# Hand-over from the expert-FFN context phase to the first token loads of the routing phase (sync engine's start condition)

A Trainium2 kernel in raw Bass, reviewed for correctness before it was run.

## The reference

~~~python
import numpy as np
import jax
import jax.numpy as jnp
def _softmax(x, axis=-1):
    return jax.nn.softmax(x, axis=axis)
def _gelu(x):
    return jax.nn.gelu(x, approximate=True)
def _silu(x):
    return jax.nn.silu(x)
def _sigmoid(x):
    return jax.nn.sigmoid(x)
def _layernorm(x, axis=-1, eps=1e-05):
    m = jnp.mean(x, axis=axis, keepdims=True)
    v = jnp.var(x, axis=axis, keepdims=True)
    return (x - m) / jnp.sqrt(v + eps)
def _scatter_add(tgt, idx, src, axis=0):
    return tgt.at[idx].add(src)
def _segment_sum(src, seg, n):
    return jax.ops.segment_sum(src, seg, n)
kernel_name = 'mk_xattn_ffn_d1_seqx_r4_61affb'
def setup_inputs(seed: int=0):
    np.random.seed(seed)
    _w = jnp.asarray
    def _rec_inputs():
        import jax
        import jax.numpy as jnp
        _rk = jax.random.key(seed)
        x = -0.000125 + 0.9999 * jax.random.normal(jax.random.fold_in(_rk, 1), (4, 512, 512), jnp.float32)
        _lenS = 512 - jax.random.randint(jax.random.fold_in(_rk, 7), (4,), 0, max(1, 512 // 4) + 1, jnp.int32)
        _lenS2 = 512 - jax.random.randint(jax.random.fold_in(_rk, 8), (4,), 0, max(1, 512 // 4) + 1, jnp.int32)
        itok_BxS_13_99985 = jax.random.randint(jax.random.fold_in(_rk, 11), (4, 512), 13, 99986, jnp.int32)
        _ctx_2048P = jax.random.normal(jax.random.fold_in(_rk, 12), (4, 16, 512), jnp.float32)
        _ctx_2048c = jax.random.dirichlet(jax.random.fold_in(_rk, 512), 0.3 * jnp.ones((16,), jnp.float32), (4, 512))
        _ctx_2048t = jnp.einsum('bsk,bkd->bsd', _ctx_2048c, _ctx_2048P)
        _ctx_2048t = _ctx_2048t * jax.lax.rsqrt(jnp.mean(jnp.square(_ctx_2048t)) + 1e-12) * 0.953939
        ctx_2048 = 6.82029e-06 + 0.0200006 * (_ctx_2048t + 0.3 * jax.random.normal(jax.random.fold_in(_rk, 612), (4, 512, 512), jnp.float32))
        return (x, itok_BxS_13_99985, ctx_2048)
    x, itok_BxS_13_99985, ctx_2048 = _rec_inputs()
    def _L0_xattn_setup():
        import jax, jax.numpy as jnp
        import numpy as np
        B, S, D = (4, 1024, 512)
        E = 4
        F = 2048 // E
        VOCAB = 25000
        key = jax.random.key(seed)
        k1, k2, k3, k4, k5 = jax.random.split(key, 5)
        hidden_states = jax.random.normal(k1, (B, S, D), dtype=jnp.float32)
        token_ids = jax.random.randint(k2, (B, S), 0, VOCAB, dtype=jnp.int64)
        Wg = jax.random.normal(k3, (E, F, D), dtype=jnp.float32) * 0.02
        Wu = jax.random.normal(k4, (E, F, D), dtype=jnp.float32) * 0.02
        Wd = jax.random.normal(k5, (E, D, F), dtype=jnp.float32) * 0.02
        return {'hidden_states': hidden_states, 'token_ids': token_ids, 'Wg': Wg, 'Wu': Wu, 'Wd': Wd}
    _L0_xattn_all = _L0_xattn_setup()
    _L0_xattn_in = {k: v for k, v in _L0_xattn_all.items() if k in ()}
    del _L0_xattn_all
    def _L0_ffn_setup():
        import jax, jax.numpy as jnp
        import numpy as np
        H = 512
        I = 256
        E = 32
        K = 4
        N_SHARED = 1
        EPS = 1e-06
        def _rmsnorm(x, w, eps=EPS):
            var = jnp.mean(jnp.square(x), axis=-1, keepdims=True)
            return x * jax.lax.rsqrt(var + eps) * w
        def _moe_core(x, gate_w, w13, w2):
            T = x.shape[0]
            N = T * K
            C = 2 * N // E
            logits = jnp.einsum('th,eh->te', x.astype(jnp.float32), gate_w.astype(jnp.float32))
            scores = jax.nn.softmax(logits, axis=-1)
            topk_w, topk_ids = jax.lax.top_k(scores, K)
            topk_w = topk_w / jnp.sum(topk_w, axis=-1, keepdims=True)
            flat_ids = topk_ids.reshape(-1)
            flat_w = topk_w.reshape(-1)
            order = jnp.argsort(flat_ids)
            sorted_eid = flat_ids[order]
            tok = order // K
            counts = jnp.zeros((E,), jnp.int32).at[flat_ids].add(1)
            starts = jnp.cumsum(counts) - counts
            pos = jnp.arange(N) - starts[sorted_eid]
            buf = jnp.zeros((E, C, x.shape[1]), x.dtype).at[sorted_eid, pos].set(x[tok], mode='drop')
            gu = jnp.einsum('ech,ehf->ecf', buf, w13)
            g, u = jnp.split(gu, 2, axis=-1)
            act = jax.nn.silu(g) * u
            eo = jnp.einsum('eci,eih->ech', act, w2)
            out_slots = eo[sorted_eid, pos]
            routed = jnp.zeros_like(x).at[tok].add(out_slots * flat_w[order][:, None])
            return routed
        key = jax.random.key(seed)
        ks = jax.random.split(key, 8)
        s = 1.0 / np.sqrt(H)
        si = 1.0 / np.sqrt(I)
        return {'hidden_states': jax.random.normal(ks[0], (1, 1024, H), jnp.float32), 'norm_w': jnp.ones((H,), jnp.float32), 'gate_w': jax.random.normal(ks[1], (E, H), jnp.float32) * s, 'w13': jax.random.normal(ks[2], (E, H, 2 * I), jnp.float32) * s, 'w2': jax.random.normal(ks[3], (E, I, H), jnp.float32) * si, 'shared_gate_w': jax.random.normal(ks[4], (H, I * N_SHARED), jnp.float32) * s, 'shared_up_w': jax.random.normal(ks[5], (H, I * N_SHARED), jnp.float32) * s, 'shared_down_w': jax.random.normal(ks[6], (I * N_SHARED, H), jnp.float32) * si}
    _L0_ffn_all = _L0_ffn_setup()
    _L0_ffn_in = {k: v for k, v in _L0_ffn_all.items() if k in ('norm_w', 'gate_w', 'w13', 'w2', 'shared_gate_w', 'shared_up_w', 'shared_down_w')}
    del _L0_ffn_all
    return {'x': x, 'itok_BxS_13_99985': itok_BxS_13_99985, 'ctx_2048': ctx_2048, 'L0_ffn_norm_w': _L0_ffn_in['norm_w'], 'L0_ffn_gate_w': _L0_ffn_in['gate_w'], 'L0_ffn_w13': _L0_ffn_in['w13'], 'L0_ffn_w2': _L0_ffn_in['w2'], 'L0_ffn_shared_gate_w': _L0_ffn_in['shared_gate_w'], 'L0_ffn_shared_up_w': _L0_ffn_in['shared_up_w'], 'L0_ffn_shared_down_w': _L0_ffn_in['shared_down_w']}
def reference(x, itok_BxS_13_99985, ctx_2048, L0_ffn_norm_w, L0_ffn_gate_w, L0_ffn_w13, L0_ffn_w2, L0_ffn_shared_gate_w, L0_ffn_shared_up_w, L0_ffn_shared_down_w):
    import jax
    import jax.numpy as jnp
    def _L0_xattn_ref(hidden_states, token_ids, Wg, Wu, Wd):
        import jax, jax.numpy as jnp
        import numpy as np
        B, S, D = (4, 1024, 512)
        E = 4
        F = 2048 // E
        VOCAB = 25000
        tokens_per_expert = VOCAB // E
        tid = jnp.clip(token_ids, 0, VOCAB - 1)
        expert_ids = jnp.minimum(tid // tokens_per_expert, E - 1)
        out = jnp.zeros_like(hidden_states)
        for e in range(E):
            g = jax.nn.silu(jnp.einsum('bsd,fd->bsf', hidden_states, Wg[e]))
            u = jnp.einsum('bsd,fd->bsf', hidden_states, Wu[e])
            y = jnp.einsum('bsf,df->bsd', g * u, Wd[e])
            out = jnp.where((expert_ids == e)[..., None], y, out)
        return out
    def _L0_ffn_ref(hidden_states, norm_w, gate_w, w13, w2, shared_gate_w, shared_up_w, shared_down_w):
        import jax, jax.numpy as jnp
        import numpy as np
        H = 512
        I = 256
        E = 32
        K = 4
        N_SHARED = 1
        EPS = 1e-06
        def _rmsnorm(x, w, eps=EPS):
            var = jnp.mean(jnp.square(x), axis=-1, keepdims=True)
            return x * jax.lax.rsqrt(var + eps) * w
        def _moe_core(x, gate_w, w13, w2):
            T = x.shape[0]
            N = T * K
            C = 2 * N // E
            logits = jnp.einsum('th,eh->te', x.astype(jnp.float32), gate_w.astype(jnp.float32))
            scores = jax.nn.softmax(logits, axis=-1)
            topk_w, topk_ids = jax.lax.top_k(scores, K)
            topk_w = topk_w / jnp.sum(topk_w, axis=-1, keepdims=True)
            flat_ids = topk_ids.reshape(-1)
            flat_w = topk_w.reshape(-1)
            order = jnp.argsort(flat_ids)
            sorted_eid = flat_ids[order]
            tok = order // K
            counts = jnp.zeros((E,), jnp.int32).at[flat_ids].add(1)
            starts = jnp.cumsum(counts) - counts
            pos = jnp.arange(N) - starts[sorted_eid]
            buf = jnp.zeros((E, C, x.shape[1]), x.dtype).at[sorted_eid, pos].set(x[tok], mode='drop')
            gu = jnp.einsum('ech,ehf->ecf', buf, w13)
            g, u = jnp.split(gu, 2, axis=-1)
            act = jax.nn.silu(g) * u
            eo = jnp.einsum('eci,eih->ech', act, w2)
            out_slots = eo[sorted_eid, pos]
            routed = jnp.zeros_like(x).at[tok].add(out_slots * flat_w[order][:, None])
            return routed
        B, S, Hd = hidden_states.shape
        residual = hidden_states
        h = _rmsnorm(hidden_states, norm_w)
        x = h.reshape(-1, Hd)
        routed = _moe_core(x, gate_w, w13, w2)
        shared = jax.nn.silu(x @ shared_gate_w) * (x @ shared_up_w) @ shared_down_w
        out = residual + (routed + shared).reshape(B, S, Hd)
        return out
    x = x + _L0_xattn_ref(_layernorm(x, axis=-1), itok_BxS_13_99985, ctx_2048, ctx_2048, ctx_2048)
    x = x + _L0_ffn_ref(_layernorm(x, axis=-1), L0_ffn_norm_w, L0_ffn_gate_w, L0_ffn_w13, L0_ffn_w2, L0_ffn_shared_gate_w, L0_ffn_shared_up_w, L0_ffn_shared_down_w)
    return x
_drawn_inputs = setup_inputs
def setup_inputs(seed=0):
    import zlib
    import numpy as np
    out = dict(_drawn_inputs(seed))
    spreads = {'L0_ffn_norm_w': (1.0, 0.2)}
    factors = {}
    for name, (base, spread) in spreads.items():
        noise = np.random.default_rng([zlib.crc32(name.encode()), seed]).standard_normal(out[name].shape)
        drawn = base * np.exp(spread * noise) if base else spread * noise
        out[name] = jnp.asarray(drawn.astype(out[name].dtype))
    for name, factor in factors.items():
        out[name] = (out[name] * factor).astype(out[name].dtype)
    return out
~~~

## The kernel before

This version passed the check below.

Parts that the change does not touch are left out, as marked.

~~~python
from contextlib import ExitStack
import concourse.bass as bass
from concourse import mybir
F32 = mybir.dt.float32
F32R = mybir.dt.float32r
BF16 = mybir.dt.bfloat16
I32 = mybir.dt.int32
U32 = mybir.dt.uint32
ALU = mybir.AluOpType
ACT = mybir.ActivationFunctionType
AX = mybir.AxisListType
P = 128
D = 512
C = D // P
TOKENS = 2048
G = TOKENS // P
E1 = 4
VOCAB = 25000
PER_EXPERT = VOCAB // E1
E2 = 32
K = 4
INNER = 256
CI = INNER // P
CAP = 2 * TOKENS * K // E2
MAX1 = 20
MAX2 = 96
MIN_PAIRS = 8
BACK1 = 7
BACK2 = 3
BACK_ADD = 8
RING = 4
MIN_QUADS = MIN_PAIRS // 2
TILE_BASE = P
STEP_PAIRS1 = MAX1 // 2 + 1
STEP_PAIRS = MAX2 // 2 + 1
STEP_ADDS = (MAX2 + BACK_ADD) // 2 + 1
PAD = P
LN_EPS = 1e-5
RMS_EPS = 1e-6
W_SETS = 3
HL = C + CI
WARM = 24
# ... lines 43 to 52 left out
        self.rel = rel
        self.n = RING * quad + off
        self.par = off % 2
        self.ring = off % RING
        self.turn = quad + off // RING
def wait(eng, sem, value):
    if isinstance(value, int) and value <= 0:
        return
    eng.wait_ge(sem, value)
def pipeline(eng, pairs, skews, emit, look=lambda pair: None):
    deepest = max(s for _, s in skews)
    first = (deepest + 3) // 2
    for pair in range(first):
        look(pair)
        for b in range(2):
            for part, s in skews:
                if 2 * pair + b - s >= 0:
                    emit(part, Tile(pair, b - s))
    if callable(pairs):
        pairs = pairs()
    with eng.Fori(first, pairs) as pair:
        look(pair)
        for b in range(2):
            for part, s in skews:
                emit(part, Tile(pair, b - s))
    look(pairs)
    for b in range(deepest):
        for part, s in skews:
            if b - s < 0:
                emit(part, Tile(pairs, b - s))
def pipeline4(eng, quads, skews, emit, look=lambda pair: None):
    deepest = max(s for _, s in skews)
    first = (deepest + 2 * RING - 1) // RING
    def body(quad):
        for u in range(RING // 2):
            look(2 * quad + u)
            for b in range(2):
                for part, s in skews:
                    t = Slot(quad, 2 * u + b - s, b - s)
                    if not isinstance(t.n, int) or t.n >= 0:
                        emit(part, t)
    for quad in range(first):
        body(quad)
    with eng.Fori(first, quads) as quad:
        body(quad)
    look(2 * quads)
    for b in range(deepest):
        for part, s in skews:
            if b - s < 0:
                emit(part, Slot(quads, b - s, b - s))
class Chain:
    def __init__(self, eng, sem):
        self.eng, self.sem, self.n = eng, sem, 0
    def __call__(self, ins):
        self.n += 1
        ins.then_inc(self.sem, 1)
        self.eng.wait_ge(self.sem, self.n)
def tensors(nc, m, top):
    sb = m.sb
    m.ident = sb("ident", [P, P], F32, top)
    m.before = sb("before", [P, P], F32, top)
    m.ones = sb("ones", [P, P], F32, top)
    m.ones_b = sb("ones_b", [P, P], BF16, top)
    m.before_b = sb("before_b", [P, P], BF16, top)
    m.iota_row = sb("iota_row", [P, P], F32, top)
    m.part_id = sb("part_id", [P, 1], F32, top)
    m.pad_row = sb("pad_row", [P, 1], F32, top)
    m.minus_half = sb("minus_half", [P, 2], F32, top)
    m.tokcol = sb("tokcol", [P, G], F32, top)
    m.normw = sb("normw", [P, D], F32, top)
    m.ghl = sb("ghl", [P, C, 2 * E2], F32R, top)
    m.gather1 = sb("gather1", [P, MAX1], I32, top)
    m.scatter1 = sb("scatter1", [P, MAX1], I32, top)
    m.tab1 = sb("tab1", [1, 2, STEP_PAIRS1], I32, top)
    m.gather2 = sb("gather2", [P, MAX2 + RING], I32, top)
    m.scatter2 = sb("scatter2", [P, MAX2], I32, top)
    m.weight2 = sb("weight2", [P, MAX2], F32, top)
    m.tab2 = sb("tab2", [1, 4, STEP_ADDS], I32, top)
    m.topw = sb("topw", [P, G, K], F32, top)
    m.last_part = sb("last_part", [P, P], F32, top)
    m.wh_s = sb("wh_s", [P, HL, D], F32R, top)
    m.wl_s = sb("wl_s", [P, HL, D], F32R, top)
    m.both = sb("both", [P, (RING + 1) * D], F32, top)
    m.tokens = m.both[:, 0:RING * D].rearrange("p (b n) -> p b n", b=RING)
def number_of_pairs(eng, entry, most):
    return eng.value_load(entry, min_val=0, max_val=most // 2 - MIN_PAIRS) + MIN_PAIRS
def number_of_quads(eng, entry):
    return eng.value_load(entry, min_val=0, max_val=MAX2 // RING - MIN_QUADS) + MIN_QUADS
def pack(dve, k, packed, entries, back, base, pairs):
    two = entries.rearrange("p (q b) -> p b q", b=2)
    digit = lambda i: two[:, i % 2, i // 2:i // 2 + pairs]
    k(dve.tensor_copy(packed, digit(back)))
    for i in range(back - 1, -1, -1):
        k(dve.scalar_tensor_tensor(out=packed, in0=packed, scalar=float(base), in1=digit(i), op0=ALU.mult, op1=ALU.add))
def looked_up(eng, row, back, base, found):
    def look(pair):
        v = eng.value_load(row[:, bass.ds(pair, 1)], min_val=0, max_val=base ** (back + 1) - 1)
        for i in range(back + 1):
            found[i - back] = (v // base ** i) % base
    return look
def semaphores(nc, stack, prefix, names):
    return {n: stack.enter_context(nc.semaphore(prefix + n)) for n in names}
def three_products(pe, acc, left_hi, left_lo, right_hi, right_lo, start, stop):
    pe.matmul(acc, left_hi, right_hi, start=start, stop=False)
    pe.matmul(acc, left_hi, right_lo, start=False, stop=False)
    return pe.matmul(acc, left_lo, right_hi, start=False, stop=stop)
def keep_busy(pe, m, acc, times):
    for _ in range(times):
        pe.matmul(acc[:, 0:P], m.ones_b[:], m.before_b[:], start=True, stop=True)
def build(nc, m):
    with ExitStack() as top:
        m.sb = lambda name, shape, dt, stack: stack.enter_context(nc.sbuf_tensor(name, shape, dt))
        tensors(nc, m, top)
        m.s = {n: top.enter_context(nc.semaphore(n)) for n in (
            "consts", "chain0", "chain1", "ctx_hi", "ctx_split", "gate_hi", "gate_split", "counted",
            "onehot", "table", "tid_loaded", "norm_loaded", "gate_loaded", "sh_loaded", "sh_hi", "prefix", "zero_pad",
            "ctx_loaded0", "ctx_loaded1", "ctx_loaded2", "ctx_loaded3", "carried", "sh_lo", "listed", "ranked", "counts", "stored",
            "rows0", "rows1", "rows2", "rows3")}
        m.carry = lambda eng: eng.sem_inc(m.s["carried"], 1)
        with ExitStack() as st:
            m.cth = m.sb("cth", [P, E1, C, D], F32R, st)
            m.ctl = m.sb("ctl", [P, E1, C, D], F32R, st)
            context(nc, m)
        with ExitStack() as st:
            m.wh = m.sb("wh", [P, W_SETS, HL, D], F32R, st)
            m.wl = m.sb("wl", [P, W_SETS, HL, D], F32R, st)
            m.raw = m.sb("raw", [P, 2, HL, D], F32, st)
            shared_routing_and_experts(nc, m)
def context(nc, m):
    with ExitStack() as st:
        def sb(name, shape, dt=F32):
            return m.sb(name, shape, dt, st)
        def ps(name, shape):
            return st.enter_context(nc.psum_tensor(name, shape, F32))
        s = semaphores(nc, st, "c_", (
            "gx0", "gx1", "xr", "stat1", "mv1", "var1", "rstd1", "h", "t1",  "t1hi", "t1lo", "g1", "sil", "a",
            "bias1", "t2", "t2hi", "t2lo", "g2", "x1", "stat2", "mv2", "var2", "rstd2", "affine", "x2", "hn", "base",  "hb0", "hb1", "gi", "si"))
        gx, hbs = (s["gx0"], s["gx1"]), (s["hb0"], s["hb1"])
        KEPT = 8
        xg = m.tokens[:, 0:2]
        xr = sb("c_xr", [P, KEPT, D])
        h = sb("c_h", [P, 2, D])
        halves = sb("c_halves", [P, 4, 2, C, P], F32R)
        hth, htl, ath, atl = (halves[:, i] for i in range(4))
        a = sb("c_a", [P, 2, D])
        x1 = sb("c_x1", [P, 2, D])
        x2 = m.tokens[:, 2:4]
        hb = sb("c_hb", [P, 2, 2, D])
        stat = sb("c_stat", [P, 2, 2, 6])
        mv = sb("c_mv", [P, 2, 2, 2])
        rs1 = sb("c_rs1", [P, 2, 3])
        rs2 = sb("c_rs2", [P, 2, 4])
        affine = sb("c_affine", [P, 2, 3])
        gidx = sb("c_gidx", [P, 2], I32)
        sidx = sb("c_sidx", [P, 2], I32)
        ps_t1, ps_t2, ps_z = (ps(n, [P, D]) for n in ("ps_t1", "ps_t2", "ps_z"))
        ps_y = [ps(f"ps_y{i}", [P, D]) for i in range(2)]
        ps_prefix, ps_table = (ps(n, [P, D]) for n in ("ps_prefix", "ps_table"))
        ps_cnt, ps_rank = ps_prefix[:, 0:E1], ps_prefix[:, E1:E1 + G * E1]
        ps_list = ps_table[:, 0:MAX1]
        SHARED = 6
        STATIC = 12
        craw = sb("craw", [P, E1, C, D])
        sraw = sb("sraw", [P, HL, D])
        graw = sb("graw", [P, C, E2])
        zeros = m.both[:, RING * D:]
        tidi = sb("tidi", [P, G], I32)
        tidf = sb("tidf", [P, G])
        M = sb("M1", [P, G, E1], BF16)
        reach = sb("reach1", [P, E1 + 1, G])
        slots = sb("slots1", [P, G, E1])
        row = sb("row1", [P, 8, E1])
        rowi = sb("row1i", [P, E1], I32)
        sel = sb("sel1", [P, 4, G])
        seli = sb("sel1i", [P, 3, G], I32)
        hot = halves[:].rearrange("p i b c n -> p (i b c n)")[:, 0:G * (P + MAX1)].rearrange("p (g n) -> p g n", g=G)
        tabf = sb("tab1f", [P, 3, MAX1])
        cmp = sb("cmp1", [1, MAX1 + 1, E1])
        tbf = sb("tb1f", [1, 2, BACK1 + MAX1 + 1])
        block = st.enter_context(nc.Block())
        def moving(n):
            return not isinstance(n, int) or n >= STATIC
        def piece(n):
            return slice(2 * (n - SHARED), 2 * (n - SHARED) + 2)
        @block.sync
        def _(sp):
            sp.dma_start(tidi[:], m.tid).then_inc(m.s["tid_loaded"], 16)
            for e in range(E1):
                sp.dma_start(craw[:, e], m.ctx_w[e]).then_inc(m.s[f"ctx_loaded{e}"], 16)
                if e == 0:
                    sp.dma_start(graw[:], m.gate_w).then_inc(m.s["gate_loaded"], 16)
            for q in gx:
                sp.wait_ge(q, 16)
            sp.dma_start(m.normw[:], m.norm_w.to_broadcast([P, D])).then_inc(m.s["norm_loaded"], 16)
            sp.dma_start(sraw[:, 0:C, 0:INNER], m.sg.rearrange("(c p) n -> p c n", p=P)).then_inc(m.s["sh_loaded"], 16)
            sp.dma_start(sraw[:, 0:C, INNER:D], m.su.rearrange("(c p) n -> p c n", p=P)).then_inc(m.s["sh_loaded"], 16)
            sp.dma_start(sraw[:, C:HL, :], m.sd.rearrange("(c p) n -> p c n", p=P)).then_inc(m.s["sh_loaded"], 16)
            sp.wait_ge(m.s["consts"], 2)
            sp.dma_start(m.out[TOKENS:TOKENS + PAD, :], zeros).then_inc(m.s["zero_pad"], 16)
            sp.wait_ge(m.s["zero_pad"], 16)
            sp.wait_ge(m.s["stored"], 1)
            for i in range(RING):
                sp.dma_start(m.tokens[:, i], m.hb_dram[i * P:(i + 1) * P, 0:D]).then_inc(m.s[f"rows{i}"], 16)
        @block.gpsimd
        def _(pool):
            k = Chain(pool, m.s["chain0"])
            k(nc.gpsimd.memset(m.ones[:], 1.0))
            nc.gpsimd.memset(m.ones_b[:], 1.0)
            nc.gpsimd.affine_select(out=m.ident[:], in_=m.ones[:], compare_op=ALU.is_equal, fill=0.0, base=0,
                                    pattern=[[-1, P]], channel_multiplier=1)
            k(nc.gpsimd.affine_select(out=m.before[:], in_=m.ones[:], compare_op=ALU.is_gt, fill=0.0, base=0,
                                      pattern=[[1, P]], channel_multiplier=-1))
            nc.gpsimd.tensor_copy(m.before_b[:], m.before[:])
            nc.gpsimd.iota(m.iota_row[:], pattern=[[1, P]], base=0, channel_multiplier=0,
                           allow_small_or_imprecise_dtypes=True)
            nc.gpsimd.iota(m.tokcol[:], pattern=[[P, G]], base=1, channel_multiplier=1,
                           allow_small_or_imprecise_dtypes=True)
            nc.gpsimd.iota(m.pad_row[:], pattern=[[0, 1]], base=TOKENS + 1, channel_multiplier=1,
                           allow_small_or_imprecise_dtypes=True).then_inc(m.s["consts"], 1)
            nc.gpsimd.iota(m.part_id[:], pattern=[[0, 1]], base=0, channel_multiplier=1,
                           allow_small_or_imprecise_dtypes=True)
            nc.gpsimd.affine_select(out=m.last_part[:], in_=m.ones[:], compare_op=ALU.is_equal, fill=0.0, base=1 - P,
                                    pattern=[[0, P]], channel_multiplier=1)
            nc.gpsimd.memset(m.minus_half[:], -0.5)
            k(nc.gpsimd.memset(zeros, 0.0))
            pool.sem_inc(m.s["consts"], 1)
            def pairs():
                pool.wait_ge(m.s["listed"], 2)
                return number_of_pairs(pool, m.tab1[0:1, 1, 0:1], MAX1)
            def emit(part, t):
                if part == "gather":
                    wait(pool, s["xr"], t.n - 1)
                    wait(pool, s["h"], t.n - 1)
                    wait(pool, gx[t.par], 16 * t.half)
                    if moving(t.n):
                        pool.wait_ge(s["gi"], t.n - STATIC + 1)
                        rows = gidx[:, t.par:t.par + 1]
                    else:
                        wait(pool, m.s["listed"], 1)
                        rows = m.gather1[:, t.n:t.n + 1]
                    m.carry(pool)
                    pool.indirect_dma_start(xg[:, t.par], None, m.x, bass.IndirectOffsetOnAxis(ap=rows, axis=0)).then_inc(gx[t.par], 16)
                elif part == "rstd1":
                    pool.wait_ge(s["mv1"], t.n + 1)
                    wait(pool, s["h"], t.n - 1)
                    m.carry(pool)
                    nc.gpsimd.tensor_scalar(rs1[:, t.par, 0:1], mv[:, 0, t.par, 1:2], 1.0, LN_EPS, ALU.mult, ALU.add).then_inc(s["var1"], 1)
                    pool.wait_ge(s["var1"], t.n + 1)
                    nc.gpsimd.tensor_tensor(rs1[:, t.par, 1:2], rs1[:, t.par, 0:1], m.minus_half[:, 0:1], ALU.pow).then_inc(s["rstd1"], 1)
                    pool.wait_ge(s["rstd1"], t.n + 1)
                    m.carry(pool)
                    nc.gpsimd.tensor_scalar(rs1[:, t.par, 2:3], mv[:, 0, t.par, 0:1], rs1[:, t.par, 1:2], -1.0,
                                            ALU.mult, ALU.mult).then_inc(s["bias1"], 1)
                elif part == "rstd2":
                    pool.wait_ge(s["mv2"], t.n + 1)
                    wait(pool, s["x2"], t.n - 1)
                    m.carry(pool)
                    var = mv[:, 1, t.par, 1:2]
                    nc.gpsimd.tensor_scalar(rs2[:, t.par, 0:1], var, 1.0, LN_EPS, ALU.mult, ALU.add)
                    nc.gpsimd.tensor_scalar(rs2[:, t.par, 1:2], var, 1.0 + RMS_EPS, RMS_EPS * LN_EPS, ALU.mult, ALU.add).then_inc(s["var2"], 1)
                    pool.wait_ge(s["var2"], t.n + 1)
                    nc.gpsimd.tensor_tensor(rs2[:, t.par, 2:4], rs2[:, t.par, 0:2], m.minus_half[:], ALU.pow).then_inc(s["rstd2"], 1)
                    pool.wait_ge(s["rstd2"], t.n + 1)
                    m.carry(pool)
                    nc.gpsimd.tensor_scalar(affine[:, t.par, 0:1], rs2[:, t.par, 2:3], 1.0, None, ALU.add)
                    nc.gpsimd.tensor_scalar(affine[:, t.par, 1:3], rs2[:, t.par, 2:4], mv[:, 1, t.par, 0:1], -1.0,
                                            ALU.mult, ALU.mult).then_inc(s["affine"], 1)
                elif part == "scatter":
                    wait(pool, hbs[t.par], 16 * t.half)
                    pool.wait_ge(s["si"], t.n + 1)
                    pool.wait_ge(s["hn"], t.n + 1)
                    pool.wait_ge(s["base"], t.n + 1)
                    m.carry(pool)
                    pool.indirect_dma_start(m.hb_dram, bass.IndirectOffsetOnAxis(ap=sidx[:, t.par:t.par + 1], axis=0),
                                            hb[:, t.par].rearrange("p a n -> p (a n)"), None,
                                            bounds_check=TOKENS - 1, oob_is_err=False).then_inc(hbs[t.par], 16)
            pipeline(pool, pairs, [("scatter", 10), ("rstd1", 2), ("rstd2", 7), ("gather", 0)], emit)
            m.carry(pool)
            count = number_of_pairs(pool, m.tab1[0:1, 1, 0:1], MAX1)
            for q in hbs:
                pool.wait_ge(q, 16 * count)
            pool.sem_inc(m.s["stored"], 1)
        @block.tensor
        def _(pe):
            pe.wait_ge(m.s["consts"], 1)
            pe.wait_ge(m.s["counted"], 1)
            for g in range(G):
                mm = pe.matmul(ps_cnt, m.ones_b[:], M[:, g, :], start=(g == 0), stop=(g == G - 1))
            mm.then_inc(m.s["counts"], 1)
            pe.matmul(ps_rank, m.before_b[:], M[:].rearrange("p g e -> p (g e)"), start=True, stop=False, skip_group_check=True)
            for g in range(1, G):
                mm = pe.matmul(ps_rank[:, g * E1:], m.ones_b[:], M[:, 0:G - g].rearrange("p g e -> p (g e)"), start=False,
                               stop=(g == G - 1), skip_group_check=True)
            mm.then_inc(m.s["ranked"], 1)
            for i in range(G):
                pe.wait_ge(m.s["onehot"], i // C + 1)
                mm = pe.matmul(ps_list, hot[:, i, 0:P], hot[:, i, P:P + MAX1], start=(i == 0), stop=(i == G - 1))
            mm.then_inc(m.s["table"], 1)
            pe.wait_ge(m.s["listed"], 2)
            pairs = number_of_pairs(pe, m.tab1[0:1, 1, 0:1], MAX1)
            expert = {}
            def turn(dst, src):
                for c in range(C):
                    mm = pe.transpose(dst[:, c * P:(c + 1) * P], src[:, c * P:(c + 1) * P], m.ident[:])
                return mm
            def product(dst, hi, lo, t):
                e = bass.ds(expert[t.off], 1)
                for c in range(C):
                    mm = three_products(pe, dst[:], hi[:, t.par, c], lo[:, t.par, c], m.cth[:, e, c, :], m.ctl[:, e, c, :],
                                        c == 0, c == C - 1)
                return mm
            def emit(part, t):
                if part == "t1":
                    if isinstance(t.n, int) and t.n <= 1:
                        pe.wait_ge(s["mv1"], 1)
                        keep_busy(pe, m, ps_z, WARM)
                    pe.wait_ge(s["h"], t.n + 1)
                    wait(pe, s["t1lo"], t.n)
                    turn(ps_t1, h[:, t.par]).then_inc(s["t1"], 1)
                elif part == "g1":
                    pe.wait_ge(m.s["ctx_split"], expert[t.off] + 1)
                    pe.wait_ge(s["t1lo"], t.n + 1)
                    wait(pe, s["a"], t.n)
                    product(ps_z, hth, htl, t).then_inc(s["g1"], 1)
                elif part == "t2":
                    pe.wait_ge(s["a"], t.n + 1)
                    wait(pe, s["t2lo"], t.n)
                    turn(ps_t2, a[:, t.par]).then_inc(s["t2"], 1)
                elif part == "g2":
                    pe.wait_ge(s["t2lo"], t.n + 1)
                    wait(pe, s["x1"], t.n - 1)
                    product(ps_y[t.par], ath, atl, t).then_inc(s["g2"], 1)
            pipeline(pe, pairs, [("t1", 3), ("t2", 5), ("g1", 4), ("g2", 6)], emit,
                     looked_up(pe, m.tab1[0:1, 0, :], BACK1, E1, expert))
            pe.wait_ge(m.s["stored"], 1)
            keep_busy(pe, m, ps_z, WARM)
        @block.scalar
        def _(act):
            def high(e):
                act.wait_ge(m.s[f"ctx_loaded{e}"], 16)
                nc.scalar.activation(m.cth[:, e], craw[:, e], ACT.Copy).then_inc(m.s["ctx_hi"], 1)
            act.wait_ge(m.s["consts"], 2)
            nc.scalar.activation(a[:, 0, 0:2], m.minus_half[:], ACT.Silu)
            high(0)
            act.wait_ge(m.s["gate_loaded"], 16)
            nc.scalar.activation(m.ghl[:, :, 0:E2], graw[:], ACT.Copy).then_inc(m.s["gate_hi"], 1)
            high(1)
            high(2)
            act.wait_ge(m.s["listed"], 2)
            pairs = number_of_pairs(act, m.tab1[0:1, 1, 0:1], MAX1)
            def emit(part, t):
                if part == "weights":
                    if isinstance(t.n, int):
                        if t.n == 2:
                            high(3)
                        if SHARED <= t.n < SHARED + HL // 2:
                            wait(act, m.s["sh_loaded"], 48)
                            nc.scalar.activation(m.wh_s[:, piece(t.n)], sraw[:, piece(t.n)], ACT.Copy).then_inc(m.s["sh_hi"], 1)
                elif part == "keep":
                    act.wait_ge(gx[t.par], 16 * (t.half + 1))
                    wait(act, s["x1"], t.n - KEPT + 1)
                    kept = xr[:, bass.ds(t.n % KEPT, 1), :]
                    nc.scalar.activation(kept, xg[:, t.par:t.par + 1, :], ACT.Copy).then_inc(s["xr"], 1)
                elif part == "silu":
                    act.wait_ge(s["g1"], t.n + 1)
                    wait(act, s["t2"], t.n - 1)
                    nc.scalar.activation(a[:, t.par], ps_z[:], ACT.Silu).then_inc(s["sil"], 1)
                elif part == "t1hi":
                    act.wait_ge(s["t1"], t.n + 1)
                    wait(act, s["g1"], t.n - 1)
                    nc.scalar.activation(hth[:, t.par].rearrange("p c n -> p (c n)"), ps_t1[:], ACT.Copy).then_inc(s["t1hi"], 1)
                elif part == "t2hi":
                    act.wait_ge(s["t2"], t.n + 1)
                    wait(act, s["g2"], t.n - 1)
                    nc.scalar.activation(ath[:, t.par].rearrange("p c n -> p (c n)"), ps_t2[:], ACT.Copy).then_inc(s["t2hi"], 1)
                elif part == "h":
                    act.wait_ge(s["bias1"], t.n + 1)
                    act.wait_ge(gx[t.par], 16 * (t.half + 1))
                    wait(act, s["t1"], t.n - 1)
                    nc.scalar.activation(h[:, t.par], xg[:, t.par], ACT.Identity, bias=rs1[:, t.par, 2:3],
                                         scale=rs1[:, t.par, 1:2]).then_inc(s["h"], 1)
                elif part == "x2":
                    act.wait_ge(s["affine"], t.n + 1)
                    wait(act, s["hn"], t.n - 1)
                    nc.scalar.activation(x2[:, t.par], x1[:, t.par], ACT.Identity, bias=affine[:, t.par, 2:3],
                                         scale=rs2[:, t.par, 3:4]).then_inc(s["x2"], 1)
                elif part == "base":
                    act.wait_ge(s["affine"], t.n + 1)
                    wait(act, hbs[t.par], 16 * t.half)
                    nc.scalar.activation(hb[:, t.par, 1], x1[:, t.par], ACT.Identity, bias=affine[:, t.par, 1:2],
                                         scale=affine[:, t.par, 0:1]).then_inc(s["base"], 1)
            pipeline(act, pairs, [("base", 9), ("x2", 8), ("t1hi", 3), ("t2hi", 5), ("keep", 2), ("weights", 0), ("h", 2), ("silu", 4)], emit)
        @block.vector
        def _(dve):
            k = Chain(dve, m.s["chain1"])
            def low(e):
                dve.wait_ge(m.s["ctx_hi"], e + 1)
                dve.tensor_tensor(m.ctl[:, e], craw[:, e], m.cth[:, e].bitcast(F32), ALU.subtract).then_inc(m.s["ctx_split"], 1)
            dve.memset(reach[:, 0, :], 1.0)
            dve.memset(reach[:, E1, :], 0.0)
            dve.memset(row[:, 3, :], 0.0)
# ... lines 454 to 569 left out
def shared_routing_and_experts(nc, m):
    with ExitStack() as st:
        def sb(name, shape, dt=F32):
            return m.sb(name, shape, dt, st)
        def ps(name, shape):
            return st.enter_context(nc.psum_tensor(name, shape, F32))
# ... lines 576 to 580 left out
        LOAN = HL * D // (2 * C * P)
        PIECES = HL // 2
        TILED, TURNED = 12, 14
# ... lines 584 to 600 left out
        M = sb("r_m", [P, G, E2], BF16)
# ... lines 602 to 627 left out
        ROWS = {"rows_a": slice(0, 2), "rows_b": slice(2, 4), "rows_c": slice(4, 6)}
# ... lines 629 to 1113 left out
def kernel(x, itok_BxS_13_99985, ctx_2048, L0_ffn_norm_w, L0_ffn_gate_w, L0_ffn_w13, L0_ffn_w2,
# ... lines 1115 to 1125 left out
    given = {n: nc.dram_tensor(n, a.shape, mybir.dt.from_np(a.dtype), kind="ExternalInput").ap() for n, a in arrays.items()}
# ... lines 1127 to 1131 left out
    m.out = nc.dram_tensor("out", (TOKENS + PAD, D), F32, kind="ExternalOutput").ap()
    m.hb_dram = nc.dram_tensor("hb_dram", (TOKENS, 2 * D), F32, kind="Internal").ap()
# ... lines 1134 to 1137 left out
~~~

## The change

The sync engine preloads the first four 128-row blocks of `hb_dram` into `m.tokens` for the routing phase. Instead of waiting for the gpsimd engine to drain its pipeline and raise `stored`, it watches the scatter semaphores `hb0` and `hb1` directly. It starts once eight scatters of each parity have landed, which together cover sixteen tiles of 128 tokens. This takes the gpsimd tail out of the path, so the loads overlap the end of the context phase.

~~~diff
--- before.py
+++ after.py
@@ -249,9 +249,10 @@
             sp.dma_start(sraw[:, C:HL, :], m.sd.rearrange("(c p) n -> p c n", p=P)).then_inc(m.s["sh_loaded"], 16)
             sp.wait_ge(m.s["consts"], 2)
             sp.dma_start(m.out[TOKENS:TOKENS + PAD, :], zeros).then_inc(m.s["zero_pad"], 16)
             sp.wait_ge(m.s["zero_pad"], 16)
-            sp.wait_ge(m.s["stored"], 1)
+            sp.wait_ge(s["hb0"], 16 * 8)
+            sp.wait_ge(s["hb1"], 16 * 8)
             for i in range(RING):
                 sp.dma_start(m.tokens[:, i], m.hb_dram[i * P:(i + 1) * P, 0:D]).then_inc(m.s[f"rows{i}"], 16)
         @block.gpsimd
         def _(pool):
~~~

## The check

The check is the build for the chip, then a run in the instruction-level simulator with its race detector on. The run must end, and the outputs must be finite and agree with the reference within bounds. The ways it can end:

A. it passes
B. a data race: two accesses to the same memory (SBUF, PSUM or DRAM) that nothing orders, a PSUM bank conflict among them
C. a semaphore race: a wait that different increments can meet, or an increment or clear that is not ordered with a wait and can change what the wait sees
D. deadlock or hang: instructions wait on each other for ever, whether the build finds the cycle, the simulator stops, or the run times out
E. NaN or inf turns up in an output or on the way
F. wrong values: finite, but they differ from the reference by more than the check allows
G. a read of memory that was never written or still holds another tile's data, or an access out of bounds
H. the build refuses the kernel: no space, an operand or instruction that the hardware rules do not allow, or a check of the builder such as low-precision accumulation
I. the chip stops the program with an error

## The review, before the run

**How many scatters there are.** The old condition was `pool.wait_ge(q, 16 * count)` on both semaphores, followed by `pool.sem_inc(m.s["stored"], 1)`. Here `count` comes from `number_of_pairs`, which allows 8 to 10 pairs. The new condition fixes the number at 8.

Tiles are per expert (`expert[t.off]` selects the weights), so the tile count is the sum of ceil(n_e/128). Ids are drawn from 13 to 99985 and clipped to 24999. Experts 0 to 2 get about 128 tokens each and expert 3 about 1664. The sum is 16 only if all four counts are multiples of 128. In practice it is 17 to 19, so `pairs` is 9 or 10 and each semaphore ends at 144 or 160. The wait for 128 leaves at least tiles 16 and 17 outstanding.

**`m.tokens`, SBUF.** The preload writes `m.tokens[:, i]` for i = 0..3. In the context phase these are not free slots: `xg = m.tokens[:, 0:2]` and `x2 = m.tokens[:, 2:4]`.

Take `pairs` = 9.
- The SP engine passes when the scatters of tiles 14 and 15 have landed. The scatter of tile 15 is issued at gpsimd step 25 (skew 10) and waits for `hn` >= 16, which covers tiles 0 to 15 only.
- ACT writes `x2` of tiles 16 and 17 at its steps 24 and 25 (skew 8), waiting for `affine` and for `hn` >= 15 or 16. The consumer that signals `hn` reads them afterwards.
- At step 24 gpsimd's `rstd2` for tile 17 waits for `x2` >= 16, which again covers tiles 0 to 15.

So no semaphore chain puts `x2` of tile 16, or the reads behind `hn` of tiles 16 and 17, before scatter 15. The SP loads for i = 2 and i = 3 write those same bytes unordered.

The `xg` half looks safe for 9 pairs. Before scatter 15, gpsimd has waited for `mv2` of tile 17, which lies downstream of that tile's `h` and matmuls. With 10 pairs, the same step-25 argument reaches `mv2` of tile 17 only, so `xg` is less well covered.

**`hb_dram`, DRAM.** Scatters 16 and 17 write `m.hb_dram` through `sidx`, and SP reads rows 0 to 511 at the same time. If the list is in token order within an expert, the last tiles probably hold high token numbers. The rows read may then already be final, but that rests on data rather than on a wait. The Trainium skill's DMA page says DMAs are not ordered by a shared queue or engine and that the full completion count is what shows the data has landed. For tiles 16 and later that count is not awaited.

**Semaphores.** Each `hb` semaphore has one DMA in flight: `wait(pool, hbs[t.par], 16 * t.half)` precedes each scatter. A value of 128 therefore means exactly the first eight scatters of that parity. Later increments running past SP's wait have a precedent that passes: `sp.wait_ge(q, 16)` on `gx`, while later gathers keep counting.

**Hang.** 128 is always reached because `pairs` >= 8. `stored` is still raised, and PE still waits on it. No cycle appears.

**Rest.**
- `zeros` lies beyond `RING * D`, so it does not overlap the preload.
- Shapes, dtypes and the `rows` increments are unchanged.
- No new instruction form is used, so the build has nothing new to refuse.
- Numerics are untouched except through the race: a clobbered `x2` would give wrong `hn`, and a stale row could read unwritten DRAM. An ordering-based detector should speak before either shows at the outputs.

**Least trusted place.** `sp.wait_ge(s["hb0"], 16 * 8)` and its twin, against the aliased `x2` slots.

Chances: A 4%, B 84%, C 5%, D 1%, E 1%, F 2%, G 2%, H 1%, I 0%.

Forecast: B

## The result

The version failed with a data race.

~~~text
RaceCondition: Single-core race (core 0)
WRITE(both) without proper synchronization with prior op READ(both) which is DVE instruction #242, but this WRITE is only synchronized with DVE instructions through #240. The current op is SDMA packets on HWDGE queue of SP (qSPDynamicHW) engines 0,1,2,3,4,5,6,7,8,9,10,11,12,13,14,15 (#13 on engine 0).
Prior Instruction I-3060 : DVE TensorTensor wait:S[c_hb0]>=R[DVE_tmp_3049] out=[dt.float32@c_hb_set:[[2048, 128], [1, 512]]] in=[dt.float32@both_set+1024:[[2560, 128], [1, 512]], dt.float32@normw_set:[[512, 128], [1, 512]]] op=AluOpType.mult  update:S[c_hn]++1
Current Instruction I-71 :  SP DMACopy out=[dt.float32@both_set+1024:[[2560, 128], [1, 512]]] in=[dt.float32@hb_dram_set+262144:[[1024, 128], [1, 512]]] queue=qSPDynamicHW mode=Copy oob_is_err=True cce_op=AluOpType.bypass single_packet=False ant_dge_precooked=True  update:S[rows2]+=16
~~~

## The repair

A later version passed the same check. Against the failing version:

~~~diff
--- before.py
+++ after.py
@@ -247,18 +247,20 @@
             sp.dma_start(sraw[:, 0:C, 0:INNER], m.sg.rearrange("(c p) n -> p c n", p=P)).then_inc(m.s["sh_loaded"], 16)
             sp.dma_start(sraw[:, 0:C, INNER:D], m.su.rearrange("(c p) n -> p c n", p=P)).then_inc(m.s["sh_loaded"], 16)
             sp.dma_start(sraw[:, C:HL, :], m.sd.rearrange("(c p) n -> p c n", p=P)).then_inc(m.s["sh_loaded"], 16)
             sp.wait_ge(m.s["consts"], 2)
             sp.dma_start(m.out[TOKENS:TOKENS + PAD, :], zeros).then_inc(m.s["zero_pad"], 16)
             sp.wait_ge(m.s["zero_pad"], 16)
             sp.wait_ge(s["hb0"], 16 * 8)
             sp.wait_ge(s["hb1"], 16 * 8)
             for i in range(RING):
+                if i == 2:
+                    sp.wait_ge(m.s["stored"], 1)
                 sp.dma_start(m.tokens[:, i], m.hb_dram[i * P:(i + 1) * P, 0:D]).then_inc(m.s[f"rows{i}"], 16)
         @block.gpsimd
         def _(pool):
             k = Chain(pool, m.s["chain0"])
             k(nc.gpsimd.memset(m.ones[:], 1.0))
             nc.gpsimd.memset(m.ones_b[:], 1.0)
             nc.gpsimd.affine_select(out=m.ident[:], in_=m.ones[:], compare_op=ALU.is_equal, fill=0.0, base=0,
                                     pattern=[[-1, P]], channel_multiplier=1)
             k(nc.gpsimd.affine_select(out=m.before[:], in_=m.ones[:], compare_op=ALU.is_gt, fill=0.0, base=0,
~~~

## Why

**The fault.** The change replaces `sp.wait_ge(m.s["stored"], 1)` with `sp.wait_ge(s["hb0"], 16 * 8)` and `sp.wait_ge(s["hb1"], 16 * 8)`. Each scatter adds 16 to the semaphore of its parity, so the new condition is met once tiles 0 to 15 have been scattered. It does not wait for the scatter of any later tile.

The loads that follow write `m.tokens[:, i]`, which the context phase still uses under other names: `xg = m.tokens[:, 0:2]` and `x2 = m.tokens[:, 2:4]`.

**How the message arises.**
- `both_set+1024` is two rows of 512, so it is `m.tokens[:, 2]`, the even slot of `x2`. The update `rows2` confirms that the writer is the load with i = 2.
- The earlier access is a DVE multiply that reads that slot and `normw`, writes `c_hb` at offset 0 and raises `c_hn`. It is the normalisation of an even tile.
- The scatter of tile 15 waits with `pool.wait_ge(s["hn"], t.n + 1)`, that is for 16, so SP inherits order over the normalisation of tiles 0 to 15. An even tile outside that set is tile 16 or later.
- The report therefore shows that the checked input has at least 9 pairs. With 8 pairs the two waits would have covered every tile.

The DVE instruction itself waits on `c_hb0`, with its value in a register. The visible per-tile waits on that semaphore are for `16 * t.half`. If DVE does the same, tile 16 waits for 128, the very value SP waits for. The read is then released when scatter 14 lands and the DMA write when scatters 14 and 15 have landed, and nothing orders one after the other.

**The repair.** The line pair `if i == 2:` / `sp.wait_ge(m.s["stored"], 1)` removes the fault. `stored` is raised only after `pool.wait_ge(q, 16 * count)` on both semaphores. Each of those scatters waited for its own `hn`, so every read behind `hn` is finished. SP issues in order, so the load with i = 3 into the odd `x2` slot is held as well. For `x2` this is a cure, not a silencing. The two `hb` waits stay; for the loads with i = 2 and i = 3 `stored` already implies them, so they play no part in removing the report.

**Why the first two loads pass.** They overwrite `xg`.
- At step 24, gpsimd's `rstd2` handles tile 17 and waits for `mv2` of 18. This comes before the scatter of tile 15, which is step 25.
- With 9 pairs, tile 17 is the last tile, and if its `mv2` depends on its `g2`, its `keep` and `h` have read `xg` before that.
- With 10 pairs, PE issues `t1` of tile 19 at step 22, waiting for `h` of 20, and `g2` of tile 17 at step 23. If `mv2` depends on `g2`, `xg` is covered there too.

The DVE lines for `mv2` are left out. The passing run agrees with this reasoning for the pair count it had.

**Not settled.**
- The loads with i = 0 and i = 1 still read rows 0 to 255 of `hb_dram` while scatters of tile 16 and later may be outstanding. No visible wait orders them. They touch different rows only if those late tiles hold no token below 256. The passing run shows that the checked input raises no objection; an input that puts such a token in a late tile was not run.
- The report does not say whether the ACT write of `x2` for tile 16 is unordered too, nor which tile #242 belongs to, nor which DVE step #240 is.

## On a chip

Yes, it can do harm: the DMA may overwrite `x2` before the VectorE multiply reads it, giving wrong normalised rows, or a late `x2` write may land on freshly loaded tokens. This rests on the code and on the Trainium skill's big-picture page, which calls unsynchronised access to the same memory by independent engines a real hazard. Whether the timing would meet on a chip was not run.

## The review in hindsight

The forecast B and its place were right. The deciding step was to look up what `m.tokens` means in the context phase ("these are not free slots"). The review then put numbers on the wait: 128 covers tiles 0 to 15, the input gives 17 to 19 tiles, and scatter 15 inherits `hn` of 16 only. The report names exactly that: the load with i = 2 against the read that raises `c_hn`.

One remark was too cautious: "With 10 pairs, the same step-25 argument reaches `mv2` of tile 17 only, so `xg` is less well covered." It assumed that only tile 17's own chain counts and did not follow PE's program order. PE has skews `("t1", 3)` and `("g2", 6)`, so `t1` of tile 19, with its wait for `h` of 20, is issued before `g2` of tile 17. By the review's own premise that `mv2` follows the matmuls, `h` is covered up to tile 19.

## What to carry to other kernels

When a wait for "all finished" is replaced by a fixed count, compare the count with the largest number of trips, not the smallest. For each buffer the released code writes, look up every other name for the same bytes, find the last read and the last write, and check whether the new count covers them. Different slices of one buffer can need different conditions: here the check passed with two slots released early and two held until `stored`. The Trainium skill's DMA page says only the full completion count shows that data has landed, so a DRAM buffer with scatters still outstanding needs the same question asked row by row.
